# A change to a kernel

A Trainium2 kernel in raw Bass. Each change is traced through the code before it is run; then its result is given, and at the end why.

## The inputs

From the reference program:

~~~python
kernel_name = 'mk_decoder_postln_d1_seqx_r2_952c42'
~~~

The reference program's inputs, by name, type and shape:

~~~text
x: float32 [16, 512, 512]
ctx_1024: float32 [16, 512, 512]
L0_attn_Wqkv: float32 [1536, 512]
L0_attn_Wout: float32 [512, 512]
L0_attn_Wgate: float32 [512, 512]
L0_attn_bgate: float32 [512]
L0_attn_decay_param: float32 [16]
L0_ffn_w_gate: float32 [1536, 512]
L0_ffn_w_up: float32 [1536, 512]
L0_ffn_w_down: float32 [512, 1536]
~~~

## The kernel

This version passes the check below. Parts that the changes do not touch are left out, as marked.

~~~python
import math
import numpy as np
import concourse.bass as bass
from concourse import mybir
from contextlib import ExitStack
F32 = mybir.dt.float32
F32R = mybir.dt.float32r
I16 = mybir.dt.int16
U16 = mybir.dt.uint16
ALU = mybir.AluOpType
ACT = mybir.ActivationFunctionType
AX = mybir.AxisListType
P = 128
NB, T, HID = 16, 512, 512
NH = 16
INNER = 1536
KC = HID // P
TT = T // P
MT = INNER // P
# ... lines 20 to 22 left out
NWG = 3 * MT // WG
# ... lines 24 to 35 left out
def wait(eng, sem, value):
    if isinstance(value, int) and value <= 0:
        return
    eng.wait_ge(sem, value)
def row_moments(dve, stats, msum, mdiff, m2, ve, parts_ready, square_ready, ve_ready, s):
    dve.tensor_tensor(msum, stats[:, :, 1], stats[:, :, 4], ALU.add).then_inc(parts_ready, 1)
    dve.tensor_tensor(mdiff, stats[:, :, 1], stats[:, :, 4], ALU.subtract).then_inc(parts_ready, 1)
    dve.scalar_tensor_tensor(m2, stats[:, :, 2], HID * LN_EPS, stats[:, :, 5], ALU.add, ALU.add).then_inc(parts_ready, 1)
# ... lines 44 to 46 left out
    dve.scalar_tensor_tensor(ve, m2, 1.0 / HID, mdiff, ALU.mult, ALU.add).then_inc(ve_ready, 1)
# ... lines 48 to 51 left out
def prepare_weights(nc, w_attn, w_ffn, w_ffn_t, wah, wal):
    NA = 5
    AR = 3
    with ExitStack() as ctx:
        used = []
        ctx.callback(lambda: (nc.clear_and_free_semaphores(used), nc.all_engine_barrier()))
        def sb(name, shape, dt=F32):
            return ctx.enter_context(nc.sbuf_tensor(name, shape, dt))
# ... lines 60 to 84 left out
        with nc.Block() as block:
# ... lines 86 to 93 left out
                def step(g, u):
                    sp.wait_ge(ratio_ready, g + 1)
                    load_ffn(g + 2, u)
# ... lines 97 to 127 left out
            def _(dve):
# ... lines 129 to 132 left out
                def scales(g, u, k):
# ... lines 134 to 136 left out
                    dve.tensor_reduce(blk_max[:, u], blocks(w_raw[:, u]), AX.X,
# ... lines 138 to 143 left out
                def quantize(g, u):
                    dve.wait_ge(ratio_ready, g + 1)
                    dve.tensor_scalar(w_int[:, u], w_int[:, u], MAGIC, -MAGIC, ALU.add, ALU.add).then_inc(int_ready, 1)
# ... lines 147 to 203 left out
def attention_phase(nc, xT, x, ctx_in, b_gate, decay_in, wah, wal, x2_dram, amax_x2):
    with ExitStack() as ctx:
        used = []
        ctx.callback(lambda: (nc.clear_and_free_semaphores(used), nc.all_engine_barrier()))
        def sb(name, shape, dt=F32):
            return ctx.enter_context(nc.sbuf_tensor(name, shape, dt))
# ... lines 210 to 284 left out
        with nc.Block() as block:
# ... lines 286 to 290 left out
                def step(s, front, back, nxt):
                    if nxt:
                        for k in range(KC):
                            load_xt(s + 1, k)
                    if front:
                        wait(sp, sql_ready, s)
                        sp.dma_start(csq[:], ctx_in[s]).then_inc(ctx_landed, 16)
                    if back:
                        sp.wait_ge(norm_ready[1], TT * s)
                        sp.dma_start(x2_dram[s - 1], xrow[:]).then_inc(x2_stored, 16)
                    if front:
                        if back:
                            sp.wait_ge(x2_stored, 16 * s)
                            sp.wait_ge(amax_step_ready, s)
                        sp.dma_start(xrow[:], x[s]).then_inc(xrow_in, 16)
# ... lines 306 to 347 left out
                def step(s, front, back):
                    if back:
                        pool.wait_ge(ctx_landed, 16 * s)
                        pool.tensor_tensor(csq[:], csq[:], csq[:], ALU.mult).then_inc(sq_ready, 1)
                        pool.wait_ge(sqh_ready, s)
                        pool.tensor_tensor(csq_l[:], csq[:], csq_h[:].bitcast(F32), ALU.subtract).then_inc(sql_ready, 1)
                        root(0, s)
                        root(1, s)
# ... lines 356 to 361 left out
            def _(act):
# ... lines 363 to 385 left out
                def step(s, par, front, back, nxt, due=True):
                    if front:
                        front_tile(s, 0, par)
                    if back:
                        for m in range(KC):
                            act.wait_ge(gate_ready, KC * (s - 1) + m + 1)
                            bank = mix_ps[(m + 1) % 2]
                            act.activation(bank[:], bank[:], ACT.Tanh, scale=0.5,
                                           bias=half_bg[:, m:m + 1]).then_inc(tanh_ready, 1)
                            if m == 0 and due:
                                normalise(1, s - 1)
                        for m in range(KC):
                            act.wait_ge(mixed, KC * (s - 1) + m + 1)
                            act.activation(ah[:, m], att[:, m], ACT.Copy).then_inc(mh_ready, 1)
                    if front:
                        front_tile(s, 1, par)
                    if back:
                        act.wait_ge(sq_ready, s)
                        wait(act, scan_ready, TT * (s - 1) if not isinstance(s, int) or s > 1 else 0)
                        act.activation(csq_h[:], csq[:], ACT.Copy).then_inc(sqh_ready, 1)
                    if front:
                        front_tile(s, 2, par)
                        front_tile(s, 3, par)
                    if nxt:
                        split_x(s + 1, (0, 1))
                    if front:
                        act.wait_ge(turned_ready, s + 1)
                        act.activation(rec_turned[:], turn_bank, ACT.Copy).then_inc(rec_turned_ready, 1)
                    if nxt:
                        split_x(s + 1, (2, 3))
                    if back:
                        normalise(0, s)
                    if front:
                        for c in range(KC):
                            act.wait_ge(o_ready, KC * s + c + 1)
                            act.activation(ah[:, c], att[:, c], ACT.Copy).then_inc(oh_ready, 1)
# ... lines 422 to 432 left out
            def _(dve):
# ... lines 434 to 436 left out
                dve.tensor_scalar(decay[:], dtmp2[:], 0.5, 0.5, ALU.mult, ALU.add).then_inc(const_dve, 1)
# ... lines 438 to 440 left out
                dve.tensor_tensor_scan(stripf, c09[:, 0:1].to_broadcast([P, T]), stripf, 0.0,
                                       ALU.mult, ALU.add).then_inc(const_dve, 1)
# ... lines 443 to 445 left out
                dve.tensor_tensor(head_bc[:], bc_high, bc_low, ALU.add).then_inc(const_dve, 1)
# ... lines 447 to 453 left out
                def front_scans(b, c, par, between=None):
# ... lines 455 to 457 left out
                    dve.scalar_tensor_tensor(phi[:, sl], qk_ps[sl][:], 0.0, phi[:, sl], ALU.max, ALU.add).then_inc(phi_ready, 1)
                    dve.wait_ge(phi_ready, n + 1)
                    wait(dve, den_ready, b)
                    dve.tensor_tensor_scan(qks[:, c], decay[:, c:c + 1].to_broadcast([P, T]), phi[:, sl, 1], 0.0,
                                           ALU.mult, ALU.add).then_inc(ks_scanned, 1)
# ... lines 463 to 469 left out
                    dve.tensor_tensor_scan(kv[:, sl], decay[:, c:c + 1].to_broadcast([P, T]), kv[:, sl], 0.0,
                                           ALU.mult, ALU.add).then_inc(kv_scanned, 1)
# ... lines 472 to 482 left out
                def second_residual(s, tiles):
                    for j in tiles:
# ... lines 485 to 487 left out
                        dve.scalar_tensor_tensor(xrow[:, j], scan_banks[j], 1.0, xrow[:, j],
                                                 ALU.add, ALU.mult).then_inc(y_ready[1], 1)
# ... lines 490 to 516 left out
                def scale_difference(s, m):
# ... lines 518 to 520 left out
                    dve.scalar_tensor_tensor(att[:, m], mix_ps[(m + 1) % 2][:], 1.0, att[:, m],
                                             ALU.add, ALU.mult).then_inc(gated, 1)
                def add_v(s, m, par):
                    dve.wait_ge(gated, KC * (s - 1) + m + 1)
                    dve.scalar_tensor_tensor(att[:, m], att[:, m], 0.5, v_sb[:, 1 - par, m],
                                             ALU.mult, ALU.add).then_inc(mixed, 1)
                def largest(s):
                    dve.wait_ge(norm_ready[1], TT * s)
                    dve.tensor_reduce(amax_step[:], xrow[:].rearrange("p j c -> p (j c)"), AX.X, ALU.max,
# ... lines 530 to 533 left out
                def step(s, par, front, back, nxt, due=True):
# ... lines 535 to 560 left out
                    if back:
                        dve.wait_ge(xrow_in, 16 * s)
                        for j in range(TT):
                            n = TT * (s - 1) + j + 1
                            dve.wait_ge(proj_ready, n)
                            dve.tensor_tensor(xrow[:, j], mix_ps[(j + 1) % 2][:], xrow[:, j], ALU.add).then_inc(y_ready[0], 1)
# ... lines 567 to 609 left out
            def _(pe):
# ... lines 611 to 638 left out
                def gate(s):
# ... lines 640 to 684 left out
                def step(s, front, back):
                    if front:
                        qkv(s, 0)
                    if back:
                        gate(s)
                    if front:
                        for c in range(1, KC):
                            qkv(s, c)
                    if back:
                        project(s, (0,))
                    if front and back:
                        project(s, (1,), lambda j: denominators(s, j))
                    elif back:
                        project(s, (1,))
                    else:
                        for j in range(TT):
                            denominators(s, j)
                    if back:
                        project(s, (2,))
                    if front:
                        turn_reciprocals(s)
                    if back:
                        project(s, (3,))
                    if front:
                        broadcast(s)
                    if back:
                        context_scan(s, front)
                step(0, True, False)
                with pe.Fori(0, (NB - 2) // 2) as i:
                    for u in range(2):
                        step(2 * i + 1 + u, True, True)
                step(NB - 1, True, True)
                step(NB, False, True)
NCH = NB * 3
CH = 4 * T
QUICK = 2
GM = 4
NG = MT // GM
NS = 2 * NB
def quantizer(dve, scale, inv, amax, sem, count):
    dve.tensor_scalar(scale, amax, 1.0 / QMAX16, TINY, ALU.mult, ALU.max).then_inc(sem, 1)
    dve.wait_ge(sem, count + 1)
    dve.reciprocal(inv, scale).then_inc(sem, 1)
# ... lines 728 to 734 stand in the diff
        def sb(name, shape, dt=F32):
            return ctx.enter_context(nc.sbuf_tensor(name, shape, dt))
        def sem(name):
            return phase_semaphore(nc, used, name)
        wh = sb("ff_wh", [P, MT, KC, P], F32R)
        wl = sb("ff_wl", [P, MT, KC, P], F32R)
        w_stage = sb("ff_w_stage", [P, 2, GM, KC * P])
        raw = sb("ff_raw", [P, 3, CH])
        group = sb("ff_group", [P, 3, CH])
        q16 = sb("ff_q16", [P, 2, KC, T], I16)
        hi = sb("ff_hi", [P, 2, KC, T], F32R)
        lo = sb("ff_lo", [P, 2, KC, T], F32R)
        g16 = sb("ff_g16", [P, 2, CH], I16)
        sr16 = sb("ff_sr16", [P, 2, CH], U16)
        gs16 = sb("ff_gs16", [P, 3, CH], I16)
        prod = sb("ff_prod", [P, 2, CH])
# ... lines 751 to 757 stand in the diff
        gate_top_all = sb("ff_gate_top_all", [P, 2])
        packed = sb("ff_packed", [P, 1 + NCH * GM])
        packed_all = sb("ff_packed_all", [P, 1 + NCH * GM])
        scales = sb("ff_scales", [P, 12])
        gmag = sb("ff_gmag", [P, 1])
        top16 = sb("ff_top16", [P, 2], I16)
        top_sr = sb("ff_top_sr", [P, 2], U16)
        top_sig = sb("ff_top_sig", [P, 1])
        amax_gs = sb("ff_amax_gs", [P, 1])
        amax_o = sb("ff_amax_o", [P, 1])
        part_max = sb("ff_part_max", [P, 1])
        tmp = sb("ff_tmp", [P, 8])
        best = sb("ff_best", [P, 8])
        best_at = sb("ff_best_at", [P, 8], mybir.dt.uint32)
        go_through = sb("ff_go_through", [P, 1], mybir.dt.int32)
        tick = sb("ff_tick", [P, 1])
        mhalf = sb("ff_mhalf", [P, TT])
        stats = sb("ff_stats", [P, TT, 6])
        msum, mdiff, msq = (sb(f"ff_{n}", [P, TT]) for n in ("msum", "mdiff", "msq"))
        var_eps = sb("ff_var_eps", [P, TT])
        rstd = sb("ff_rstd", [P, TT])
        nmr = sb("ff_nmr", [P, TT])
        x2 = raw
        up16, o16, x2_res = g16, sr16, group
        banks = [ctx.enter_context(nc.psum_tensor(f"ff_ps{i}", [P, T], F32)) for i in range(8)]
        turn_ps, out_ps = banks[0:2], banks[2:8]
        s_x, inv_x, s_u, inv_u, s_g, inv_g, s_gs, inv_gs, gs_factor, s_o, inv_o, o_factor = (
            scales[:, i:i + 1] for i in range(12))
        w_in = [sem(f"ff_w_in{i}") for i in range(2)]
        wh_ready, wl_ready = sem("ff_wh_ready"), sem("ff_wl_ready")
# ... lines 788 to 795 left out
        out_ready, evacuated = sem("ff_out_ready"), sem("ff_evacuated")
        gate_max_ready, gate_top_ready, gate_top_known = sem("ff_gate_max_ready"), sem("ff_gate_top_ready"), sem("ff_gate_top_known")
# ... lines 798 to 818 left out
        def group_of(w, i):
            return w[:, (i % NG) * GM:(i % NG + 1) * GM].rearrange("p m k n -> p m (k n)")
# ... lines 821 to 825 left out
        with nc.Block() as block:
            @block.sync
            def _(sp):
# ... lines 829 to 842 left out
                def gate_step(b, par, ahead, loads=True):
                    for g in range(NG):
                        sp.wait_ge(evacuated, GM * (NG * b + g + 1))
                        sp.dma_start(gate_dram[NG * b + g], group[:, g]).then_inc(stored[g], 16)
# ... lines 847 to 852 left out
                def up_step(b, par, ahead):
                    if ahead:
                        load_q(b + 1, 1 - par, 16 * (NB // 2))
                    for g in range(NG):
# ... lines 857 to 862 left out
                        sp.wait_ge(evacuated, GM * (NG * (NB + b) + g + 1))
                        sp.dma_start(up_dram[t], group[:, g]).then_inc(stored[g], 16)
# ... lines 865 to 893 left out
                for g in range(NG):
                    sp.wait_ge(sr_ready, NCH - NG + g + 1)
# ... lines 896 to 904 left out
                with sp.If(every > 0):
                    sp.dma_start(group[:, 0], gate_dram[0]).then_inc(a_in, 16)
                    with sp.Fori(0, NCH - 1) as t:
                        sp.wait_ge(a_gs, t + 1)
                        sp.dma_start(group[:, 0], gate_dram[t + 1]).then_inc(a_in, 16)
                    sp.wait_ge(gs_again, 1)
                    sp.dma_start(group[:, 0], gate_dram[0]).then_inc(b_in, 16)
                    sp.dma_start(group[:, 1], up_dram[0]).then_inc(b_in, 16)
                    with sp.Fori(0, NCH - 1) as t:
# ... lines 914 to 916 left out
                        sp.dma_start(group[:, 0], gate_dram[t + 1]).then_inc(b_in, 16)
                        sp.dma_start(group[:, 1], up_dram[t + 1]).then_inc(b_in, 16)
                    sp.wait_ge(b_gs, NCH)
                    sp.dma_start(gs_chunks[NCH - 1], gs16[:, 0]).then_inc(b_stored, 16)
                    sp.wait_ge(b_stored, 16 * NCH)
                    sp.wait_ge(b_taken, NCH + 1)
                    for g in range(NG):
                        load_gs(0, g)
                with sp.Else():
                    cells = [sp.value_load(best_at[0:1, n:n + 1], min_val=0, max_val=NCH * GM - 1) for n in range(QUICK)]
                    for n in range(QUICK):
                        chunk = nc.s_assert_within(cells[n] >> 2, 0, NCH - 1, skip_runtime_bounds_check_because=(
                            "a cell below NCH * GM shifted by two is below NCH"))
                        cols = bass.ds((cells[n] & 3) * T, T)
                        sp.dma_start(cand_g[:, n], gs_chunks[chunk, :, cols]).then_inc(cand_in, 16)
                        sp.dma_start(prod[:, 0, n * T:(n + 1) * T], up_dram[chunk, :, cols]).then_inc(cand_in, 16)
                    sp.wait_ge(cell_ready, NCH)
                    for g in range(NG):
                        load_gs(0, g)
                sp.wait_ge(o_reduced, 1)
                def down_loads(b, par, k, ahead):
                    if k is not None:
                        sp.wait_ge(d_stored[par], 16 * k)
                    sp.dma_start(x2_res[:, par], x2_dram[b]).then_inc(d_x2_in[par], 16)
                    if ahead:
                        for g in range(NG):
                            t = NG * b + g
                            sp.wait_ge(up16_ready, t + 1)
                            sp.dma_start(raw[:, g], up_dram[t + NG]).then_inc(d_up_in[g], 16)
                            sp.wait_ge(o16_ready, t + 1)
                            load_gs(b + 1, g)
                down_loads(0, 0, None, True)
                down_loads(1, 1, None, True)
                with sp.Fori(1, NB // 2 - 1) as i:
                    for u in range(2):
                        down_loads(2 * i + u, u, i, True)
                down_loads(NB - 2, 0, NB // 2 - 1, True)
                down_loads(NB - 1, 1, NB // 2 - 1, False)
                for u in range(2):
                    sp.wait_ge(d_stored[u], 16 * (NB // 2))
            @block.gpsimd
            def _(pool):
                pool.memset(ident[:], 0.0).then_inc(consts, 1)
                pool.memset(mhalf[:], -0.5).then_inc(consts, 1)
                pool.partition_all_reduce(amax_x2[:], amax_x2[:], P, bass.bass_isa.ReduceOp.max).then_inc(amax_all, 1)
# ... lines 962 to 968 stand in the diff
                    pool.wait_ge(sig_ready, t + 1)
                    if not (first and g < 2):
                        pool.wait_ge(gs_ready, t - 1)
                    wait(pool, tick_done, t)
                    pool.tensor_tensor(tick[:], mhalf[:, 0:1], mhalf[:, 0:1], ALU.mult).then_inc(tick_done, 1)
                    pool.tensor_scalar(sr16[:, (NG * par + g) % 2], raw[:, g], 65536.0, 0.0, ALU.mult, ALU.add).then_inc(sr_ready, 1)
                def up_step(b, par, ahead):
                    for g in range(NG):
                        if g < NG - 1:
                            round_sigmoid(b, par, g + 1, isinstance(b, int) and b == 0)
                        elif ahead:
                            round_sigmoid(b + 1, 1 - par, 0)
                round_sigmoid(0, 0, 0, True)
                up_step(0, 0, True)
                with pool.Fori(0, (NB - 2) // 2) as i:
                    for u in range(2):
                        up_step(2 * i + 1 + u, (1 + u) % 2, True)
                up_step(NB - 1, 1, False)
                pool.wait_ge(packed_ready, 2)
                pool.partition_all_reduce(packed_all[:], packed[:], P, bass.bass_isa.ReduceOp.max).then_inc(all_ready, 1)
                every = all_needed(pool)
                with pool.If(every > 0):
                    pool.wait_ge(gs_max_part, 1)
                    pool.partition_all_reduce(amax_gs[:], amax_gs[:], P, bass.bass_isa.ReduceOp.max).then_inc(gs_reduced, 1)
                with pool.Else():
                    pool.memset(part_max[:], 0.0).then_inc(gs_reduced, 1)
                def round_up(b, par, g, first=False):
                    t = NG * b + g
                    pool.wait_ge(d_up_in[g], 16 * (b + 1))
                    if not (first and g < 2):
                        pool.wait_ge(o16_ready, t - 1)
                    pool.wait_ge(tick_done, NCH + t)
                    pool.tensor_tensor(tick[:], mhalf[:, 0:1], mhalf[:, 0:1], ALU.mult).then_inc(tick_done, 1)
                    pool.tensor_scalar(up16[:, (NG * par + g) % 2], raw[:, g], inv_u, 0.0, ALU.mult, ALU.add).then_inc(up16_ready, 1)
# ... lines 1003 to 1006 left out
                pool.partition_all_reduce(amax_o[:], amax_o[:], P, bass.bass_isa.ReduceOp.max).then_inc(o_reduced, 1)
# ... lines 1008 to 1015 left out
                            round_up(2 * i + u, u, g)
                            if g == 0:
                                root(2 * i + u - 2)
                root(NB - 2)
                root(NB - 1)
            @block.scalar
            def _(act):
                def weights_high(i):
                    act.wait_ge(w_in[i % 2], 16 * (i // 2 + 1))
                    if i >= NG:
                        act.wait_ge(out_ready, MT * (NB * (i // NG) - 1) + GM * (i % NG + 1))
                    act.activation(group_of(wh, i), w_stage[:, i % 2], ACT.Copy).then_inc(wh_ready, 1)
                def quantize(b, par):
                    for c in range(KC):
                        act.wait_ge(turned, KC * b + c + 1)
                        if c == 0 and not (isinstance(b, int) and b < 2):
                            act.wait_ge(q_stored[par], 16 * (b // 2) if isinstance(b, int) else 16 * ((b - par) >> 1))
                        act.activation(q16[:, par, c], turn_ps[c % 2][:], ACT.Copy, scale=inv_x).then_inc(q_ready, 1)
                        act.wait_ge(q_ready, KC * b + c + 1)
                        act.activation(hi[:, par, c], q16[:, par, c], ACT.Copy).then_inc(hi_ready, 1)
                def high(b, par):
                    act.wait_ge(q_in[par], 16 * (b // 2 + 1) if isinstance(b, int) else 16 * ((b - par) >> 1) + 16)
                    for c in range(KC):
                        act.activation(hi[:, par, c], q16[:, par, c], ACT.Copy).then_inc(hi_ready, 1)
                def evacuate(s, par, g, tiles):
                    for m in tiles:
                        n = MT * s + GM * g + m
                        act.wait_ge(out_ready, n + 1)
                        act.activation(group[:, g, m * T:(m + 1) * T], out_ps[(GM * g + m) % 6][:], ACT.Copy,
                                       scale=s_x).then_inc(evacuated, 1)
                def gate_step(b, par, ahead, first=False):
# ... lines 1047 to 1053 stand in the diff
                        if g == 1 and ahead:
                            quantize(b + 1, 1 - par)
                def gate_chunk_16(b, par, g, first=False):
                    t = NG * b + g
                    act.wait_ge(raw_in[g], 16 * (b + 1))
                    if not (first and g < 2):
                        act.wait_ge(gs_ready, t - 1)
                    act.activation(g16[:, (NG * par + g) % 2], raw[:, g], ACT.Copy, scale=inv_g).then_inc(g16_ready, 1)
                def gate_chunk_sigmoid(b, par, g):
                    t = NG * b + g
                    act.wait_ge(g16_ready, t + 1)
                    act.activation(raw[:, g], g16[:, (NG * par + g) % 2], ACT.Sigmoid, scale=s_g).then_inc(sig_ready, 1)
                def up_step(b, par, ahead, first=False):
                    for g in range(NG):
# ... lines 1068 to 1076 stand in the diff
                        if more:
                            gate_chunk_16(nb, npar, ng, first and ng > 0)
                        evacuate(NB + b, par, g, (2,))
                        if more:
                            gate_chunk_sigmoid(nb, npar, ng)
                        evacuate(NB + b, par, g, (3,))
                        if first and g < NG - 1:
                            weights_high(NG + g + 1)
                        if not ahead:
                            weights_high(2 * NG + g)
                        if g == 1 and ahead:
                            high(b + 1, 1 - par)
                weights_high(0)
                act.wait_ge(scale_ready, 2)
                quantize(0, 0)
                gate_step(0, 0, True, True)
                gate_step(1, 1, True)
                with act.Fori(1, (NB - 2) // 2) as i:
                    for u in range(2):
# ... lines 1096 to 1110 stand in the diff
                gate_chunk_16(0, 0, 0, True)
                gate_chunk_sigmoid(0, 0, 0)
                up_step(0, 0, True, True)
                with act.Fori(0, (NB - 2) // 2) as i:
                    for u in range(2):
                        up_step(2 * i + 1 + u, (1 + u) % 2, True)
                up_step(NB - 1, 1, False)
                every = all_needed(act)
                with act.If(every > 0):
                    def gate_again(inc16, incsig, ready16, k, src):
                        act.activation(g16[:, 0], src, ACT.Copy, scale=inv_g).then_inc(inc16, 1)
                        act.wait_ge(ready16, k)
                        act.activation(src, g16[:, 0], ACT.Sigmoid, scale=s_g).then_inc(incsig, 1)
                    with act.Fori(0, NCH) as t:
                        act.wait_ge(a_in, 16 * t + 16)
                        gate_again(a_g16, a_sig, a_g16, t + 1, group[:, 0])
                    act.wait_ge(gs_again, 1)
                    with act.Fori(0, NCH) as t:
                        act.wait_ge(b_in, 32 * t + 32)
                        act.activation(g16[:, 1], group[:, 1], ACT.Copy, scale=inv_u).then_inc(b_u16, 1)
                        gate_again(b_g16, b_sig, b_g16, t + 1, group[:, 0])
                with act.Else():
                    act.wait_ge(cand_in, 32 * QUICK)
                    act.activation(cand_u[:].rearrange("p n t -> p (n t)"), prod[:, 0, 0:QUICK * T], ACT.Copy,
                                   scale=inv_u).then_inc(cand_ready, 1)
                def normalise(b, par):
                    act.wait_ge(nmr_ready, b + 1)
                    for j in range(TT):
                        cols = slice(j * HID, (j + 1) * HID)
                        act.activation(x2_res[:, par, cols], x2_res[:, par, cols], ACT.Identity, scale=rstd[:, j:j + 1],
                                       bias=nmr[:, j:j + 1]).then_inc(norm_ready, 1)
                    act.wait_ge(norm_ready, TT * (b + 1))
                    act.dma_start(out[b], x2_res[:, par]).then_inc(d_stored[par], 16)
                def oh_chunk(b, par, g):
                    t = NG * b + g
                    act.wait_ge(o16_ready, t + 1)
                    if not (isinstance(b, int) and b == 0 and g < 2):
                        act.wait_ge(part_used, TT * (t - 1))
                    sl = (NG * par + g) % 2
                    act.activation(flat(hi[:, sl]), o16[:, sl].bitcast(I16), ACT.Copy).then_inc(oh_ready, 1)
                def down_step(b, par, back):
                    oh_chunk(b, par, 0)
                    if back:
                        normalise(b - 2, par)
                    oh_chunk(b, par, 1)
                    oh_chunk(b, par, 2)
                down_step(0, 0, False)
                down_step(1, 1, False)
                with act.Fori(1, NB // 2) as i:
                    for u in range(2):
                        down_step(2 * i + u, u, True)
                normalise(NB - 2, 0)
                normalise(NB - 1, 1)
            @block.vector
            def _(dve):
                def weights_low(i):
                    dve.wait_ge(wh_ready, i + 1)
                    dve.tensor_tensor(group_of(wl, i), w_stage[:, i % 2], group_of(wh, i).bitcast(F32),
                                      ALU.subtract).then_inc(wl_ready, 1)
                def low(s, par):
                    for c in range(KC):
                        dve.wait_ge(hi_ready, KC * s + c + 1)
                        dve.tensor_tensor(lo[:, par, c], q16[:, par, c], hi[:, par, c].bitcast(F32),
                                          ALU.subtract).then_inc(lo_ready, 1)
                def gate_step(b, par, ahead, first=False):
                    for g in range(NG):
                        t = NG * b + g
                        if g == 2 and ahead:
# ... lines 1179 to 1187 stand in the diff
                    dve.wait_ge(sr_ready, t + 1)
                    if not (isinstance(b, int) and b == 0):
                        dve.wait_ge(gs_stored[g], 16 * b)
                    dve.scalar_tensor_tensor(gs16[:, g], sr16[:, sl], gs_factor, g16[:, sl], ALU.mult, ALU.mult).then_inc(gs_ready, 1)
                def up_step(b, par, ahead, first=False):
                    for g in range(NG):
                        t = NG * b + g
                        nb, npar, ng = (b, par, g + 1) if g < NG - 1 else (b + 1, 1 - par, 0)
                        if g == 2 and ahead:
                            low(NB + b + 1, 1 - par)
                        if first and g > 0:
                            weights_low(NG + g)
                        dve.wait_ge(evacuated, GM * (NG * (NB + b) + g + 1))
                        dve.tensor_reduce(up_max[:, bass.ds(t, 1)], group[:, g], AX.X, ALU.max,
                                          apply_absolute_value=True).then_inc(up_max_ready, 1)
                        dve.wait_ge(gs_ready, t + 1)
                        dve.tensor_tensor(prod[:, 0], gs16[:, g], group[:, g], ALU.mult).then_inc(prod_ready, 1)
                        dve.wait_ge(prod_ready, t + 1)
                        dve.tensor_reduce(cell_max[:, bass.ds(GM * t, GM)], prod[:, 0].rearrange("p (m t) -> p m t", t=T), AX.X,
                                          ALU.max, apply_absolute_value=True).then_inc(cell_ready, 1)
                        if g < NG - 1 or ahead:
                            gated(nb, npar, ng)
                        if not ahead and g < NG - 1:
                            weights_low(2 * NG + g)
                dve.wait_ge(amax_all, 1)
                dve.tensor_scalar(s_x, amax_x2[:], 1.0 / QMAX16, TINY, ALU.mult, ALU.max).then_inc(scale_ready, 1)
                dve.wait_ge(scale_ready, 1)
                dve.reciprocal(inv_x, s_x).then_inc(scale_ready, 1)
                dve.wait_ge(scale_ready, 2)
                weights_low(0)
                low(0, 0)
                gate_step(0, 0, True, True)
                with dve.Fori(0, (NB - 2) // 2) as i:
# ... lines 1221 to 1229 stand in the diff
                dve.tensor_tensor(gmag[:], gate_top_all[:, 0:1], gate_top_all[:, 1:2], ALU.max).then_inc(sc, 1)
                dve.wait_ge(sc, 1)
                n = quantizer(dve, s_g, inv_g, gmag[:], sc, 1)
                dve.tensor_scalar(top16[:, 0:1], gate_top_all[:, 0:1], inv_g, 0.0, ALU.mult, ALU.add).then_inc(top_ready, 1)
                dve.tensor_scalar(tmp[:, 3:4], s_g, SIG_STEP, None, ALU.mult).then_inc(sc, 1)
                dve.wait_ge(top_sig_ready, 1)
                dve.tensor_scalar(top_sr[:, 0:1], top_sig[:], 65536.0, 0.0, ALU.mult, ALU.add).then_inc(top_ready, 1)
                dve.wait_ge(top_ready, 2)
                dve.tensor_tensor(amax_gs[:], top16[:, 0:1], top_sr[:, 0:1], ALU.mult).then_inc(top_ready, 1)
                dve.wait_ge(top_ready, 3)
                dve.wait_ge(sc, 4)
                dve.tensor_tensor(tmp[:, 4:5], amax_gs[:], tmp[:, 3:4], ALU.mult).then_inc(sc, 1)
                dve.wait_ge(sc, 5)
                n = quantizer(dve, s_gs, inv_gs, tmp[:, 4:5], sc, 5)
                dve.tensor_tensor(gs_factor, tmp[:, 3:4], inv_gs, ALU.mult).then_inc(gs_known, 1)
                dve.wait_ge(gs_known, 1)
                gated(0, 0, 0)
                up_step(0, 0, True, True)
                with dve.Fori(0, (NB - 2) // 2) as i:
                    for u in range(2):
                        up_step(2 * i + 1 + u, (1 + u) % 2, True)
                up_step(NB - 1, 1, False)
                dve.wait_ge(up_max_ready, NCH)
                dve.tensor_reduce(packed[:, 0:1], up_max[:], AX.X, ALU.max).then_inc(packed_ready, 1)
                dve.wait_ge(cell_ready, NCH)
                dve.tensor_copy(packed[:, 1:], cell_max[:]).then_inc(packed_ready, 1)
                dve.memset(amax_o[:], 0.0).then_inc(sc, 1)
                dve.wait_ge(all_ready, 1)
                dve.max(best[:], packed_all[:, 1:]).then_inc(sc, 1)
                dve.wait_ge(sc, 9)
                n = quantizer(dve, s_u, inv_u, packed_all[:, 0:1], sc, 9)
                dve.max_index(best_at[:], best[:], packed_all[:, 1:]).then_inc(sc, 1)
                dve.scalar_tensor_tensor(tmp[:, 1:2], s_u, 2.0 * QMAX16, best[:, QUICK:QUICK + 1], ALU.mult, ALU.add).then_inc(sc, 1)
# ... lines 1263 to 1265 left out
                dve.scalar_tensor_tensor(tmp[:, 5:6], tmp[:, 4:5], SILU_SURE, tmp[:, 2:3], ALU.is_lt, ALU.max).then_inc(sc, 1)
# ... lines 1267 to 1269 left out
                with dve.If(every > 0):
                    dve.memset(amax_gs[:], 0.0).then_inc(a_taken, 1)
                    with dve.Fori(0, NCH) as t:
                        dve.wait_ge(a_sig, t + 1)
                        dve.tensor_scalar(sr16[:, 0], group[:, 0], 65536.0, 0.0, ALU.mult, ALU.add).then_inc(a_sr, 1)
# ... lines 1275 to 1278 left out
                        dve.tensor_reduce(part_max[:], prod[:, 0], AX.X, ALU.max, apply_absolute_value=True).then_inc(a_max, 1)
                        dve.wait_ge(a_max, t + 1)
                        dve.tensor_tensor(amax_gs[:], amax_gs[:], part_max[:], ALU.max).then_inc(a_taken, 1)
                    dve.wait_ge(a_taken, NCH + 1)
# ... lines 1283 to 1291 left out
                    def product_again(t):
                        dve.wait_ge(b_sig, t + 1)
                        dve.tensor_scalar(sr16[:, 0], group[:, 0], 65536.0, 0.0, ALU.mult, ALU.add).then_inc(b_sr, 1)
# ... lines 1295 to 1301 left out
                        dve.tensor_reduce(part_max[:], prod[:, 0], AX.X, ALU.max, apply_absolute_value=True).then_inc(b_max, 1)
# ... lines 1303 to 1306 left out
                    with dve.Fori(1, NCH) as t:
                        product_again(t)
                    dve.memset(part_max[:], 0.0).then_inc(o_max_part, 1)
                with dve.Else():
# ... lines 1311 to 1314 left out
                    dve.tensor_reduce(amax_o[:], prod[:, 1, 0:QUICK * T], AX.X, ALU.max, apply_absolute_value=True).then_inc(o_max_part, 1)
# ... lines 1316 to 1337 left out
                def sums(b, par, k):
                    dve.wait_ge(d_x2_in[par], 16 * (k + 1))
                    for j in range(TT):
# ... lines 1341 to 1343 left out
                        dve.scalar_tensor_tensor(x2_res[:, par, cols], banks[TT * par + j][:], s_o, x2_res[:, par, cols],
                                                 ALU.mult, ALU.add).then_inc(sum_ready, 1)
# ... lines 1346 to 1355 left out
                    ol_chunk(b, par, 0)
                    if k is not None and bias:
                        norm_bias(b - 2)
                    product(b, par, 2)
                    ol_chunk(b, par, 1)
                    if k is not None:
                        sums(b - 1, 1 - par, k)
                    if ahead:
                        product(b + 1, 1 - par, 0)
                    ol_chunk(b, par, 2)
                product(0, 0, 0)
                down_step(0, 0)
                down_step(1, 1, 0, False)
                down_step(2, 0, 0)
                down_step(3, 1, 1)
                with dve.Fori(2, NB // 2 - 1) as i:
                    for u in range(2):
                        down_step(2 * i + u, u, i - 1 + u)
                down_step(NB - 2, 0, NB // 2 - 2)
                down_step(NB - 1, 1, NB // 2 - 1, ahead=False)
                norm_bias(NB - 2)
                sums(NB - 1, 1, NB // 2 - 1)
                norm_bias(NB - 1)
            @block.tensor
            def _(pe):
                pe.wait_ge(consts, 3)
                def turn(b, par, tiles):
                    pe.wait_ge(x2_in[par], 16 * (b // 2 + 1) if isinstance(b, int) else 16 * ((b - par) >> 1) + 16)
                    for c in tiles:
                        wait(pe, q_ready, KC * b + c - 1)
                        for j in range(TT):
# ... lines 1387 to 1407 stand in the diff
                            turn(s + 1, 1 - par, (2, 3))
                turn(0, 0, range(KC))
                step(0, 0, True, 0, True)
                step(1, 1, True)
                with pe.Fori(1, (NB - 2) // 2) as i:
                    for u in range(2):
                        step(2 * i + u, u, True)
# ... lines 1415 to 1424 stand in the diff
                        pe.wait_ge(ol_ready, NG * b + g + 1)
                        if g == 0 and (not isinstance(b, int) or b > 1):
                            pe.wait_ge(sum_ready, TT * (b - 1))
                        for j in range(TT):
                            rows = slice(j * P, (j + 1) * P)
                            o = banks[TT * par + j][:].rearrange("p (m n) -> p m n", n=P)
                            for k in range(KC):
                                mh, ml = (w[:, g * KC:(g + 1) * KC, k] for w in (wh, wl))
                                pe.matmul(o, hi[:, sl, k, rows], mh, start=(g == 0 and k == 0), stop=False)
                                pe.matmul(o, hi[:, sl, k, rows], ml, start=False, stop=False)
                                mm = pe.matmul(o, lo[:, sl, k, rows], mh, start=False, stop=(g == NG - 1 and k == KC - 1))
                            mm.then_inc(part_used, 1)
                pe.wait_ge(evacuated, MT * NS)
                pe.wait_ge(wl_ready, 3 * NG)
                down_step(0, 0)
                down_step(1, 1)
                with pe.Fori(1, NB // 2) as i:
                    for u in range(2):
                        down_step(2 * i + u, u)
def decoder(nc, xT, x, ctx_in, w_attn, w_ffn, b_gate, decay, out):
    def scratch(name, shape, dt=F32):
        return nc.dram_tensor(name, shape, dt, kind="Internal").ap()
    w_ffn_t = scratch("w_ffn_t", (NWG, P, WG, T))
    x2_dram = scratch("x2_rows", (NB, P, TT, HID))
    q_dram = scratch("x2_ints", (P, NB, KC, T), I16)
    up_dram = scratch("up_products", (NCH, P, CH))
    gate_dram = scratch("gate_products", (NCH, P, CH))
    gs_dram = scratch("gate_ints", (NB, NG, P, CH), I16)
    with ExitStack() as ctx:
        amax_x2 = ctx.enter_context(nc.sbuf_tensor("amax_x2", [P, 1], F32))
        with ExitStack() as attn:
# ... lines 1456 to 1460 left out
def kernel(**inputs):
# ... lines 1462 to 1464 left out
    arrays = {
# ... lines 1466 to 1470 left out
        "w_ffn": np.ascontiguousarray(np.concatenate(
            [a["L0_ffn_w_up"].reshape(MT, P, HID), a["L0_ffn_w_gate"].reshape(MT, P, HID),
             a["L0_ffn_w_down"].reshape(KC, P, 3, HID).transpose(2, 0, 1, 3).reshape(MT, P, HID)])
# ... lines 1474 to 1485 left out
~~~

## The check

Each version is built for the chip and then run in the instruction-level simulator with its race detector on. The run must end, and the outputs must be finite and agree with the reference within bounds. A version can fail by a data race, a semaphore race, a deadlock, NaN or inf, wrong values, a read of memory that it has not written, or a refusal by the build. The simulator fills memory that was never written with NaN and refuses most reads of bytes that still belong to an earlier tile. The race detector takes semaphore waits and drains, with what follows from them, as order. Queue order serves between TensorE's matmuls and transposes, except in the row-tile case below; on another engine it does not order a compute instruction's write after an earlier compute instruction's read, whatever the distance. It also counts as data races, when nothing orders them, two engines on one PSUM bank and 32-partition quadrant, reads included; two matmuls from different row tiles of one tiling mode into one bank and quadrant; and two Pool instructions in which different Q7 cores both read or both write the same 16 partitions, the cores being counted from each operand's start partition. A wait on an engine's compute instruction covers its earlier compute instructions. Most reads of SBUF or PSUM bytes last written under another tensor's name are refused, padding included.

## Change 1, to the kernel above

~~~diff
--- before.py
+++ after.py
@@ -728,7 +728,7 @@
     dve.wait_ge(sem, count + 2)
     return count + 2
 def ffn_phase(nc, x2_dram, w_ffn_t, q_dram, up_dram, gate_dram, gs_dram, amax_x2, out):
-    SILU_SURE = 1e30
+    SILU_SURE = 0.28
     with ExitStack() as ctx:
         used = []
         ctx.callback(lambda: (nc.clear_and_free_semaphores(used), nc.all_engine_barrier()))
@@ -751,7 +751,7 @@
         cand_g = sb("ff_cand_g", [P, QUICK, T], I16)
         cand_u = sb("ff_cand_u", [P, QUICK, T], I16)
         ident = sb("ff_ident", [P, P])
-        gate_max = sb("ff_gate_max", [P, 2, NCH])
+        gate_max = sb("ff_gate_max", [P, 2, NB * MT])
         up_max = sb("ff_up_max", [P, NCH])
         cell_max = sb("ff_cell_max", [P, NCH * GM])
         gate_top = sb("ff_gate_top", [P, 2])
@@ -962,7 +962,7 @@
                 pool.wait_ge(consts, 2)
                 pool.affine_select(out=ident[:], in_=ident[:], compare_op=ALU.not_equal, fill=1.0,
                                    base=0, pattern=[[-1, P]], channel_multiplier=1).then_inc(consts, 1)
-                pool.wait_ge(gate_top_ready, 2)
+                pool.wait_ge(gate_top_ready, 3)
                 pool.partition_all_reduce(gate_top_all[:], gate_top[:], P, bass.bass_isa.ReduceOp.max).then_inc(gate_top_known, 1)
                 def round_sigmoid(b, par, g, first=False):
                     t = NG * b + g
@@ -1047,7 +1047,6 @@
                     for g in range(NG):
                         if not first:
                             act.wait_ge(stored[g], 16 * b)
-                            act.wait_ge(gate_max_ready, 2 * (NG * (b - 1) + g) + 2)
                         evacuate(b, par, g, range(GM))
                         if first and g < NG - 1:
                             weights_high(g + 1)
@@ -1068,9 +1067,7 @@
                         nb, npar, ng = (b, par, g + 1) if g < NG - 1 else (b + 1, 1 - par, 0)
                         more = g < NG - 1 or ahead
                         act.wait_ge(stored[g], 16 * (NB + b))
-                        if first:
-                            act.wait_ge(gate_max_ready, 2 * (NG * (NB - 1) + g) + 2)
-                        else:
+                        if not first:
                             act.wait_ge(up_max_ready, NG * (b - 1) + g + 1)
                             act.wait_ge(prod_ready, NG * (b - 1) + g + 1)
                         evacuate(NB + b, par, g, (0, 1))
@@ -1096,15 +1093,12 @@
                         gate_step(2 * i + u, u, True)
                 gate_step(NB - 2, 0, True)
                 act.wait_ge(stored[0], 16 * (NB - 1))
-                act.wait_ge(gate_max_ready, 2 * (NG * (NB - 2)) + 2)
                 evacuate(NB - 1, 1, 0, range(GM))
                 weights_high(NG)
                 act.wait_ge(stored[1], 16 * (NB - 1))
-                act.wait_ge(gate_max_ready, 2 * (NG * (NB - 2) + 1) + 2)
                 evacuate(NB - 1, 1, 1, range(GM))
                 high(0, 0)
                 act.wait_ge(stored[2], 16 * (NB - 1))
-                act.wait_ge(gate_max_ready, 2 * (NG * (NB - 2) + 2) + 2)
                 evacuate(NB - 1, 1, 2, range(GM))
                 act.wait_ge(top_ready, 1)
                 act.activation(top_sig[:], top16[:, 0:1], ACT.Sigmoid, scale=s_g).then_inc(top_sig_ready, 1)
@@ -1179,9 +1173,12 @@
                             low(b + 1, 1 - par)
                         if first and g > 0:
                             weights_low(g)
-                        dve.wait_ge(evacuated, GM * (t + 1))
-                        dve.tensor_reduce(gate_max[:, 0, bass.ds(t, 1)], group[:, g], AX.X, ALU.max).then_inc(gate_max_ready, 1)
-                        dve.tensor_reduce(gate_max[:, 1, bass.ds(t, 1)], group[:, g], AX.X, ALU.min, negate=True).then_inc(gate_max_ready, 1)
+                        for m in range(GM):
+                            n = MT * b + GM * g + m
+                            ps = out_ps[(GM * g + m) % 6][:]
+                            dve.wait_ge(evacuated, n + 1)
+                            dve.tensor_reduce(gate_max[:, 0, bass.ds(n, 1)], ps, AX.X, ALU.max).then_inc(gate_max_ready, 1)
+                            dve.tensor_reduce(gate_max[:, 1, bass.ds(n, 1)], ps, AX.X, ALU.min, negate=True).then_inc(gate_max_ready, 1)
                 def gated(b, par, g):
                     t = NG * b + g
                     sl = (NG * par + g) % 2
@@ -1221,9 +1218,11 @@
                     for u in range(2):
                         gate_step(2 * i + 1 + u, (1 + u) % 2, True)
                 gate_step(NB - 1, 1, False)
-                dve.wait_ge(gate_max_ready, 2 * NCH)
+                dve.wait_ge(gate_max_ready, 2 * NB * MT)
                 for n in range(2):
                     dve.tensor_reduce(gate_top[:, n:n + 1], gate_max[:, n], AX.X, ALU.max).then_inc(gate_top_ready, 1)
+                dve.wait_ge(gate_top_ready, 2)
+                dve.tensor_scalar(gate_top[:], gate_top[:], s_x, 0.0, ALU.mult, ALU.add).then_inc(gate_top_ready, 1)
                 weights_low(NG)
                 low(NB, 0)
                 dve.wait_ge(gate_top_known, 1)
@@ -1387,21 +1386,23 @@
                             mm = pe.transpose(turn_ps[c % 2][:, j * P:(j + 1) * P],
                                               x2[:, par, j * HID + c * P:j * HID + (c + 1) * P], ident[:])
                         mm.then_inc(turned, 1)
-                def tile(s, par, m, first):
+                def tile(s, par, m, first, gate):
                     if not (first and m < 6):
                         pe.wait_ge(evacuated, MT * s + m - 5)
+                        if gate and (not isinstance(s, int) or s < NB or m < 6):
+                            pe.wait_ge(gate_max_ready, 2 * (MT * s + m - 5))
                     for k in range(KC):
                         o = out_ps[m % 6][:]
                         pe.matmul(o, wh[:, m, k], hi[:, par, k], start=(k == 0), stop=False)
                         pe.matmul(o, wh[:, m, k], lo[:, par, k], start=False, stop=False)
                         mm = pe.matmul(o, wl[:, m, k], hi[:, par, k], start=False, stop=(k == KC - 1))
                     mm.then_inc(out_ready, 1)
-                def step(s, par, turn_next=False, weights=None, first=False):
+                def step(s, par, turn_next=False, weights=None, first=False, gate=True):
                     pe.wait_ge(lo_ready, KC * (s + 1))
                     for m in range(MT):
                         if weights is not None and m % GM == 0:
                             pe.wait_ge(wl_ready, weights + m // GM + 1)
-                        tile(s, par, m, first)
+                        tile(s, par, m, first, gate)
                         if m == 5 and turn_next:
                             turn(s + 1, 1 - par, (0, 1))
                         if m == 7 and turn_next:
@@ -1415,10 +1416,10 @@
                 step(NB - 2, 0, True)
                 step(NB - 1, 1)
                 step(NB, 0, weights=NG)
-                step(NB + 1, 1)
+                step(NB + 1, 1, gate=False)
                 with pe.Fori(NB // 2 + 1, NB) as i:
                     for u in range(2):
-                        step(2 * i + u, u)
+                        step(2 * i + u, u, gate=False)
                 def down_step(b, par):
                     for g in range(NG):
                         sl = (NG * par + g) % 2
~~~

### Trace

1. Hunks in order.
 - `SILU_SURE` goes from 1e30 to 0.28, which feeds `tmp[:, 5:6]` and probably the `every` branch.
 - `gate_max` grows from [P,2,48] to [P,2,192].
 - Pool waits for `gate_top_ready` 3 instead of 2.
 - ACT loses its `gate_max_ready` waits in `gate_step`, the first `up_step` and the unrolled last gate step.
 - DVE `gate_step` reduces `out_ps` banks per tile instead of `group`.
 - After the top reduction, `gate_top` is scaled by `s_x`.
 - PE `tile` gains a `gate_max_ready` wait, and `step` gains `gate`. Steps from NB+1 pass `gate=False`.

2. Does the larger buffer fit? Bytes per partition:
 - wh+wl 49152, w_stage 16384, raw+group 49152: 114688.
 - q16 8192, hi+lo 32768: 155648.
 - g16+sr16 16384, gs16 12288, prod 16384: 200704.
 - cand 4096, ident 512: 205312.
 - gate_max 1536, up_max 192, cell_max 768: 207808.
 - packed pair 1544, and about 400 for the remaining small tensors: about 209760.
 The Trainium skill's SBUF page puts usable space at about 208 KiB, 212992 bytes. That leaves about 3.2 KB, and rounding some twenty-five small tensors to 32 bytes costs under 1 KB. No further allocation is printed, so it fits.

3. Bank order in the gate phase. ACT evacuates `out_ps[(GM*g+m)%6]` and increments `evacuated`. DVE does `wait_ge(evacuated, n + 1)` with n = 12b+4g+m, then reads the same bank. For b=0, n=0: bank 0, wait 1. For b=7, g=2, m=3: n=95, bank 11%6=5, wait 96. For b=15: n=191, wait 192. ACT may meanwhile read tile n+1, which is another bank. Could ACT reread bank k while DVE reads it? ACT's next read waits `out_ready` of tile n+6, and PE writes that tile only after the new wait.

4. PE wait value. Tile N = 12s+m waits `evacuated` N-5 and `gate_max_ready` 2(N-5). The old occupant is N-6, whose second reduce brings the count to 2(N-5). First trip, s=0, m=6: value 2, tile 0 released. Middle, s=8, m=0: 2·91=182, the two reduces of tile 90. Step NB, m=0..5: 2·187 to 2·192=384, where the last equals the total. For m≥6 at s=16 the occupant is an up tile, which DVE never reads from PSUM. At s≥17 all occupants are up tiles, so `gate=False` loses nothing. Inside the gate `Fori`, `not isinstance(s, int)` keeps the wait. The bank conflict suspicion ends on that line.

5. Does the new PE wait close a cycle? DVE at g=2 first runs `low(b+1)`, needing ACT `quantize(b+1)` after `evacuate` of g=1, which needs `turned` from PE after m=7. PE's m=7 needs `gate_max_ready` 2(12b+2), produced in DVE's g=0. DVE has done eight tiles before `low`. PE m=11 needs six of them, and step b+1 then waits for `lo_ready` anyway. In step 0, m=4 needs `wl_ready` 2: DVE's `weights_low(1)` follows its g=0 reduces, and ACT's `weights_high(1)` follows evacuating tiles 0–3. Tile 8 needs `weights_low(2)`, placed after `low(1)`, and `turn` (2,3) comes before tile 8. At step NB, PE needs 374 first, and DVE finishes all 384 before `weights_low(NG)`. There is no cycle.

6. Removed ACT waits. They kept ACT from overwriting `group[:, g]` while DVE reduced it. DVE no longer reads `group` in the gate phase. The SP store still reads it, covered by `stored[g]` waits at 16b, 16(NB-1) and 16·NB for the first up step. Later up steps keep `up_max_ready` and `prod_ready`. Did anything else ride on them? `weights_high(NG)` overwrites `wh` group 0, which `weights_low(0)` read. It waits `out_ready`, behind PE's `wl_ready` wait. `quantize` overwrites `hi` and `q16` that `low(b-1)` read. Its `turned` wait follows PE's `lo_ready` wait of step b-1. `high` is likewise behind `out_ready` of a later step. These orders hold transitively.

7. Values. `group` was fp32 of ps times `s_x`. Now max(ps) and -min(ps) are taken first and multiplied after. `s_x` is positive (floored by `TINY`) and equal on all partitions, because `amax_x2` was all-reduced. Rounding is monotone, so the maxima agree up to possible last-bit engine differences. `gate_top` is scaled after `wait_ge(gate_top_ready, 2)`, and its increment makes 3, which Pool awaits. The n slots 0..191 cover `gate_max` exactly, so its full read finds no unwritten cell. DVE reading one fp32 PSUM input and writing SBUF is legal.

8. The threshold. `(tmp4 < SILU_SURE) max tmp2` was always 1 at 1e30, so the exhaustive path was presumably always taken. With 0.28, a top SiLU above 0.28 is certain to exceed the negative lobe's magnitude of about 0.2785, so the shortcut is mathematically sound. The `Else` blocks may now run. The lines of `all_needed` and `go_through` are left out.

9. `Else` bodies. SP issues two DMAs per n with QUICK=2, 64 increments, matching ACT's `cand_in, 32 * QUICK`. Chunk is cell>>2 and column (cell&3)·512, matching `cell_max` index 4t+m. SP overwrites `prod[:, 0]`, last read by DVE's cell reductions. Those precede `best_at`, which SP must have awaited to load it; that wait lies in left-out lines. ACT fills `cand_u` and signals `cand_ready`. DVE reduces `prod[:, 1]` into `amax_o` and increments `o_max_part` once, as in the other branch. `gs16` reloads follow `cell_ready` NCH. The gs store wait and DVE's lines 1311–1314 are left out; no printed line shows a fault.

10. Weighing. The riskiest new access is DVE's PSUM read against PE's reuse of the bank, closed by `pe.wait_ge(gate_max_ready, 2 * (MT * s + m - 5))`. The remaining risk is the newly live quick branch, partly unseen. The forecast is a pass.

Verdict before the run: it passes the check (chance of passing: 83 in 100).

### Result

The version passed the check. It also gave the right result on a Trainium2 chip.

## Why change 1 passed

A near version failed with a data race:

~~~text
PsumBankConflict: PSUM bank conflict (core 0): Activation READ(ff_ps2) and the earlier DVE READ(ff_ps2) both use PSUM bank 2, partitions 0-31, and nothing orders them: the earlier instruction is DVE instruction #1443 and engine Activation is only synchronized with DVE instructions through #1441.
Prior Instruction I-5546 : DVE TensorReduce out=[dt.float32@ff_gate_max_set+192:[[384, 128], [1, 1]]] in=[dt.float32@ff_ps2_set:[[512, 128], [1, 512]]] op=AluOpType.min axis=AxisListType.X negate=True  update:S[ff_gate_max_ready]++1
[cut]
~~~

From that version to this one:

~~~diff
--- before.py
+++ after.py
@@ -1177,5 +1177,5 @@
                             n = MT * b + GM * g + m
                             ps = out_ps[(GM * g + m) % 6][:]
-                            dve.wait_ge(out_ready, n + 1)
+                            dve.wait_ge(evacuated, n + 1)
                             dve.tensor_reduce(gate_max[:, 0, bass.ds(n, 1)], ps, AX.X, ALU.max).then_inc(gate_max_ready, 1)
                             dve.tensor_reduce(gate_max[:, 1, bass.ds(n, 1)], ps, AX.X, ALU.min, negate=True).then_inc(gate_max_ready, 1)
~~~

The easiest place to break is one `out_ps` bank shared by three engines. ACT and DVE both read it, and PE then refills it.

`dve.wait_ge(evacuated, n + 1)` puts both DVE reductions of tile n after ACT's read. `pe.wait_ge(gate_max_ready, 2 * (MT * s + m - 5))` puts PE's refill after them. ACT's next read of that bank waits on `out_ready`, so it follows the refill.

The near version waited on `out_ready`, which lets DVE start as soon as ACT may. The message names I-5546, a min reduction writing `ff_gate_max_set+192`. That is slot 1, n = 0, reading `ff_ps2`, which is `out_ps[0]` because `out_ps` is `banks[2:8]`. The ACT read is likely tile 0's evacuation; the message gives no id for it. ACT was synchronized with DVE only through #1441, and the min is #1443.

The deciding rule is in the check and on the Trainium skill's PSUM page: two engines on one bank and quadrant conflict, read against read included. That page reports an error and wrong data on trn2 for such reads. The near version on a chip is not run.

ACT's dropped `gate_max_ready` waits lose nothing, since DVE's gate maxima no longer read `group`. `gate=False` is sound because those tiles refill banks holding up tiles.

The trace in hindsight. The forecast was right. Steps 3 and 4 decided it: the `evacuated` wait orders ACT before DVE, and `gate_max_ready` orders DVE before PE.

Step 3's "bank 0" and "bank 11%6=5" hold as indices into `out_ps`, not as PSUM bank numbers: `out_ps[0]` is `ff_ps2`, PSUM bank 2, and `out_ps[5]` is `ff_ps7`. The ordering argument is unaffected.

The other counts hold: 95 and 96, 91 and 182, 374 to 384, and 64 increments.

Step 8 guessed that the exhaustive path was "presumably always taken". Steps 8 and 9 rested on left-out lines for the branch choice, the `best_at` wait and the candidate product. The pass settles space, deadlock and values on the path the test inputs took; which branch ran is not printed.

To carry over. When a second engine starts reading a PSUM bank that another engine also reads, check an ordering between the two readers as well as from the last reader to the PE refill. A shared wait on the producer's semaphore orders neither reader against the other.
